# Mixed attention and feed-forward layers ending in a routed mixture of experts

A Trainium2 kernel in Tile, and a series of changes to it. Each change is traced through the code, then its result is given.

The residual stream `xb` stays in SBUF for all 1024 tokens, and each layer adds to it in turn through matmuls into PSUM tags `mm`, `tp` and `acc`, with weights staged in `stg` slots and activations in the `acts` tags. Routing picks eight experts per token, gives each choice a row in `slots`, and scatters the normalised tile `h` into the DRAM table `hs`, which holds 64 × 192 = 12288 zero-filled rows. The expert loop takes two experts at a time: it loads 384 rows as `hb`, computes the gated feed-forward and stores `yb` into the same rows of `ysd`. The gathers then fetch each token's eight rows from `ysd` and add them with weights `w8`; choices beyond `CAP` point at the zero row `NROWS` and are handled under `tc.If(rv > 0)`. Tile derives the semaphores from tile accesses, except among the scatters, which are declared independent, and each `hb` load is tied to every scatter by hand.

## The kernel

This version passes the check below.

~~~python
from contextlib import ExitStack
import numpy as np
import concourse.bacc as bacc
import concourse.bass as bass
import concourse.tile as tile
from concourse import mybir
from concourse._compat import with_exitstack
from concourse.bass_utils import run_bass_kernel_spmd
from concourse.masks import make_identity
F32 = mybir.dt.float32
BF16 = mybir.dt.bfloat16
I32 = mybir.dt.int32
AF = mybir.ActivationFunctionType
ALU = mybir.AluOpType
AX = mybir.AxisListType
P = 128
B, S, D = 4, 256, 256
NTOK = B * S
NT = NTOK // P
CH = 512
NCH = NTOK // CH
TPC = CH // P
LN_EPS = 1e-5
QEPS = 1e-5
ROUND = 1.5 * 2.0**23
E0, VOCAB_PER_E0 = 4, 12500 // 4
I0 = 768
H1, DH1 = 8, 32
I1 = 704
I2 = 1024
H3, HD3, R3, QC3, KVC3, LOOKBACK = 16, 128, 64, 96, 64, 8
NEG = 1e30
E3, I3, K3 = 64, 96, 8
GU_GROUP, DN_GROUP = 4, 8
CAP = 192
RPP = 2 * CAP // P
NROWS = E3 * CAP
def chunks_of(n):
    return [(i, min(P, n - i)) for i in range(0, n, P)]
@with_exitstack
def model(ctx: ExitStack, tc: tile.TileContext, a: dict, out: bass.AP):
    nc = tc.nc
    PSUM = bass.MemoryType.PSUM
    const = ctx.enter_context(tc.tile_pool(name="const", bufs=1))
    psum = ctx.enter_context(tc.tile_pool(name="psum", bufs=2, space=PSUM))
    small = ctx.enter_context(tc.tile_pool(name="small", bufs=6))
    before_experts = ExitStack()
    stage = before_experts.enter_context(tc.tile_pool(name="stage", bufs=8))
    acts = before_experts.enter_context(tc.tile_pool(name="acts", bufs=2))
    dram = ctx.enter_context(tc.tile_pool(name="dram", bufs=1, space=bass.MemoryType.DRAM))
    def ps_mm(shape, name):
        return psum.tile(shape, F32, tag="mm", name=name, bufs=4)
    def ps_tp(shape, name, dtype=F32):
        return psum.tile(shape, dtype, tag="tp", name=name, bufs=2)
    def ps_acc(shape, name):
        return psum.tile(shape, F32, tag="acc", name=name, bufs=2)
    def staged(parts, cols, name):
        t = stage.tile([P, 2048], F32, tag="stg", name=name)
        return t[:parts, :cols]
    def act2(shape, name, dtype=F32):
        return acts.tile(shape, dtype, tag="act2", name=name, bufs=12)
    def act4(shape, name):
        return acts.tile(shape, F32, tag="act4", name=name, bufs=8)
    def scal(n, name):
        return small.tile([P, n], F32, tag=f"s{n}", name=name)
    xb = [const.tile([P, 2, D], F32, tag=f"x{b}", name=f"x{b}") for b in range(B)]
    def x_t(t):
        return xb[t // 2][:, t % 2, :]
    for b in range(B):
        nc.sync.dma_start(xb[b], a["x"][b].rearrange("(h p) d -> p h d", p=P))
    ctxT = const.tile([P, 2, NTOK], F32, tag="ctxT", name="ctxT")
    nc.scalar.dma_start(ctxT, a["ctxT"].rearrange("(c p) r -> p c r", p=P))
    ids = const.tile([P, 2 * NT], I32, tag="ids", name="ids")
    nc.sync.dma_start(ids, a["ids"])
    ident = const.tile([P, P], F32, tag="ident", name="ident")
    make_identity(nc, ident)
    identb = const.tile([P, P], BF16, tag="identb", name="identb")
    nc.vector.tensor_copy(identb, ident)
    ones = const.tile([P, P], F32, tag="ones", name="ones")
    nc.gpsimd.memset(ones, 1.0)
    mhalf = const.tile([P, 1], F32, tag="mhalf", name="mhalf")
    nc.gpsimd.memset(mhalf, -0.5)
    w0 = []
    for name in ("w0_gate", "w0_up"):
        t = staged(P, 2 * I0, name)
        nc.sync.dma_start(
            t.rearrange("p (c i) -> p c i", c=2), a[name].rearrange("(c p) i -> p c i", p=P)
        )
        w0.append(t)
    t = staged(P, 6 * D, "w0_down")
    nc.sync.dma_start(
        t.rearrange("p (c d) -> p c d", c=6), a["w0_down"].rearrange("(c p) d -> p c d", p=P)
    )
    w0.append(t)
    sc0 = const.tile([P, 12], F32, tag="sc0", name="sc0")
    nc.sync.dma_start(sc0, a["w0_scales"])
    def row_bcast(name, n):
        t = const.tile([P, n], F32, tag=name, name=name)
        nc.sync.dma_start(t, a[name].partition_broadcast(P))
        return t
    dsc0 = row_bcast("w0_dscale", D)
    cx = const.tile([P, NT, D], F32, tag="cx", name="cx")
    nc.sync.dma_start(cx, a["ctx"].rearrange("b (h p) d -> p (b h) d", p=P))
    hs = dram.tile([NROWS, D], F32, tag="hs", name="hs")
    ysd = dram.tile([NROWS + 1, D], F32, tag="ysd", name="ysd")
    zero = const.tile([P, D], F32, tag="zero", name="zero")
    nc.gpsimd.memset(zero, 0.0)
    nc.sync.dma_start(
        hs[:, :].rearrange("(p j) d -> p j d", p=P),
        zero.unsqueeze(1).to_broadcast([P, NROWS // P, D]),
    )
    nc.sync.dma_start(ysd[NROWS:, :], zero[:1, :])
    def layernorm(t, pool=None):
        st = small.tile([P, 6], F32, tag="bst", name="bst")
        nc.vector.bn_stats(st, x_t(t))
        mv = scal(2, "mv")
        nc.vector.bn_aggr(mv, st)
        rstd = scal(1, "rstd")
        nc.gpsimd.tensor_scalar(rstd, mv[:, 1:2], LN_EPS, None, ALU.add)
        nc.gpsimd.tensor_tensor(rstd, rstd, mhalf, ALU.pow)
        h = (pool or acts).tile([P, D], F32, tag="h", name="h", bufs=2 if pool else 4)
        nc.vector.tensor_scalar(h, x_t(t), mv[:, 0:1], rstd, ALU.subtract, ALU.mult)
        return h
    def ln_transposed(c):
        hT = act4([P, 2, CH], "hT")
        for k in range(TPC):
            h = layernorm(c * TPC + k)
            tp = ps_tp([P, 2, P], "tp_h")
            for dc in range(2):
                nc.tensor.transpose(tp[:, dc, :], h[:, dc * P : (dc + 1) * P], ident)
            nc.scalar.copy(hT[:, :, k * P : (k + 1) * P], tp)
        return hT
    def add_to_x(t, y):
        nc.vector.tensor_add(x_t(t), y, x_t(t))
    def softmax_rows(e, s, rows, scale):
        nb = scal(rows, "nb")
        nc.vector.tensor_reduce(nb, s, AX.X, ALU.max, negate=True)
        if scale != 1.0:
            nc.gpsimd.tensor_scalar(nb, nb, scale, None, ALU.mult)
        tot = scal(rows, "tot")
        for r in range(rows):
            nc.scalar.activation(
                e[:, r, :], s[:, r, :], AF.Exp, bias=nb[:, r : r + 1], scale=scale,
                accum_out=tot[:, r : r + 1],
            )
        inv = scal(rows, "inv")
        nc.vector.reciprocal(inv, tot)
        for r in range(rows):
            nc.vector.tensor_scalar_mul(e[:, r, :], e[:, r, :], inv[:, r : r + 1])
    def fp8_round(w):
        m = act4(w.shape, "q8")
        nc.vector.tensor_scalar(
            m.bitcast(I32), w.bitcast(I32), 0x7F800000, None, ALU.bitwise_and
        )
        nc.vector.tensor_scalar(m, m, 2.0**-6, 1.5 * 2.0**20, ALU.max, ALU.mult)
        nc.vector.tensor_add(w, w, m)
        nc.vector.tensor_sub(w, w, m)
        nc.vector.tensor_scalar(m, w, 1.1 * 2.0**119, 0.0, ALU.mult, ALU.mult)
        nc.gpsimd.tensor_add(w, w, m)
    def ternary(parts, n_weights, name):
        ab = scal(len(parts), name + "_ab")
        nc.gpsimd.memset(ab, 0.0)
        for k, (w, _) in enumerate(parts):
            nc.vector.tensor_reduce(
                ab[: w.shape[0], k : k + 1], w, AX.X, ALU.add, apply_absolute_value=True
            )
        ps = ps_acc([P, len(parts)], "ps_ab")
        nc.tensor.matmul(ps, ones, ab, start=True, stop=True)
        mean = const.tile([P, 1], F32, tag=name + "_m", name=name + "_m")
        nc.vector.tensor_reduce(mean, ps, AX.X, ALU.add)
        nc.vector.tensor_scalar(mean, mean, 1.0 / n_weights, QEPS, ALU.mult, ALU.max)
        inv = scal(1, name + "_i")
        nc.vector.reciprocal(inv, mean)
        for w, q in parts:
            r = inv[: w.shape[0]]
            nc.vector.tensor_scalar(w, w, r, 1.0, ALU.mult, ALU.min)
            nc.vector.tensor_scalar(w, w, -1.0, ROUND, ALU.max, ALU.add)
            nc.vector.tensor_scalar(q, w, ROUND, None, ALU.subtract)
        return mean
    def quantise(src, n, c_w):
        am = scal(1, "am")
        nc.vector.tensor_reduce(am, src, AX.X, ALU.max, apply_absolute_value=True)
        nc.vector.tensor_scalar(am, am, QEPS, None, ALU.max)
        s = scal(1, "qs")
        nc.vector.reciprocal(s, am)
        nc.vector.tensor_scalar(s, s, 127.0, None, ALU.mult)
        big = act4([P, n], "qbig")
        nc.vector.tensor_scalar(big, src, s, ROUND, ALU.mult, ALU.add)
        q = act2([P, n], "q", BF16)
        nc.vector.tensor_scalar(q, big, ROUND, None, ALU.subtract)
        back = []
        for c in c_w:
            k = scal(1, "qb")
            nc.vector.tensor_scalar(k, am, c, 1.0 / 127.0, ALU.mult, ALU.mult)
            back.append(k)
        return q, back
    def transposed_bf16(q, n):
        cs = chunks_of(n)
        tp = ps_tp([P, len(cs), P], "tp_q", BF16)
        qT = act2([P, len(cs), P], "qT", BF16)
        for k, (o, w) in enumerate(cs):
            nc.tensor.transpose(tp[:w, k, :], q[:, o : o + w], identb)
        full = n // P
        nc.scalar.copy(qT[:, :full, :], tp[:, :full, :])
        if n % P:
            nc.scalar.copy(qT[: n % P, full, :], tp[: n % P, full, :])
        return qT
    idf = const.tile([P, 2 * NT], F32, tag="idf", name="idf")
    nc.vector.tensor_copy(idf, ids)
    emask = const.tile([P, E0, NT], F32, tag="emask", name="emask")
    for e in range(E0):
        lo, hi = float(e * VOCAB_PER_E0), float((e + 1) * VOCAB_PER_E0)
        m = emask[:, e, :]
        if e == 0:
            nc.vector.tensor_scalar(m, idf[:, :NT], hi, None, ALU.is_lt)
        elif e == E0 - 1:
            nc.vector.tensor_scalar(m, idf[:, :NT], lo, None, ALU.is_ge)
        else:
            below = scal(NT, "below")
            nc.vector.tensor_scalar(below, idf[:, :NT], hi, None, ALU.is_lt)
            nc.vector.scalar_tensor_tensor(m, idf[:, :NT], lo, below, ALU.is_ge, ALU.mult)
    def ctx_rows(dc, b, o, n):
        return ctxT[:, dc, b * S + o : b * S + o + n]
    for c in range(NCH):
        hT = ln_transposed(c)
        for e in range(E0):
            gu = act4([P, 2, CH], "gu0")
            for fc in range(2):
                ps = ps_mm([P, CH], "ps_p")
                for dc in range(2):
                    nc.tensor.matmul(
                        ps, ctx_rows(dc, e, fc * P, P), hT[:, dc, :],
                        start=dc == 0, stop=dc == 1,
                    )
                g = act2([P, CH], "g0")
                nc.scalar.activation(g, ps, AF.Silu)
                nc.vector.tensor_mul(gu[:, fc, :], ps, g)
            for k in range(TPC):
                t = c * TPC + k
                y = ps_acc([P, D], "ps_y")
                for fc in range(2):
                    nc.tensor.matmul(
                        y, gu[:, fc, k * P : (k + 1) * P], ctx_rows(fc, e, 0, D),
                        start=fc == 0, stop=fc == 1,
                    )
                nc.vector.scalar_tensor_tensor(
                    x_t(t), y, emask[:, e, t : t + 1], x_t(t), ALU.mult, ALU.add
                )
    for w in w0:
        for half in range(2):
            n = w.shape[1] // 2
            fp8_round(w[:, half * n : (half + 1) * n])
    wg0 = w0[0].rearrange("p (c i) -> p c i", c=2)
    wu0 = w0[1].rearrange("p (c i) -> p c i", c=2)
    wd0 = w0[2].rearrange("p (c d) -> p c d", c=6)
    st1 = []
    for name in ("w1_1", "w1_3"):
        t = staged(P, 2 * I1, name)
        nc.sync.dma_start(
            t.rearrange("p (c i) -> p c i", c=2), a[name].rearrange("(c p) i -> p c i", p=P)
        )
        st1.append(t)
    t = staged(P, 6 * D, "w1_2")
    nc.sync.dma_start(
        t[:, : 5 * D].rearrange("p (c d) -> p c d", c=5),
        a["w1_2"][: 5 * P].rearrange("(c p) d -> p c d", p=P),
    )
    nc.sync.dma_start(t[: I1 - 5 * P, 5 * D :], a["w1_2"][5 * P :])
    st1.append(t)
    for c in range(NCH):
        hT = ln_transposed(c)
        fuse = [act4([P, 2, CH], "fuse") for _ in range(3)]
        for ic in range(6):
            pg, pu = ps_mm([P, CH], "ps_g"), ps_mm([P, CH], "ps_u")
            for ps, w in ((pg, wg0), (pu, wu0)):
                for dc in range(2):
                    nc.tensor.matmul(
                        ps, w[:, dc, ic * P : (ic + 1) * P], hT[:, dc, :],
                        start=dc == 0, stop=dc == 1,
                    )
            g = act2([P, CH], "g1")
            nc.scalar.activation(g, pg, AF.Silu, scale=sc0[:, ic : ic + 1])
            nc.vector.scalar_tensor_tensor(
                fuse[ic // 2][:, ic % 2, :], pu, sc0[:, 6 + ic : 7 + ic], g, ALU.mult, ALU.mult
            )
        for k in range(TPC):
            y = ps_acc([P, D], "ps_y")
            for ic in range(6):
                nc.tensor.matmul(
                    y, fuse[ic // 2][:, ic % 2, k * P : (k + 1) * P], wd0[:, ic, :],
                    start=ic == 0, stop=ic == 5,
                )
            ys = acts.tile([P, D], F32, tag="ys", name="ys", bufs=2)
            nc.vector.tensor_mul(ys, y, dsc0)
            nc.gpsimd.tensor_add(x_t(c * TPC + k), ys, x_t(c * TPC + k))
    q1 = [const.tile([P, 2 * I1], BF16, tag=f"q1{k}", name=f"q1{k}") for k in range(2)]
    q12 = const.tile([P, 6 * D], BF16, tag="q12", name="q12")
    mean1 = [ternary([(st1[k], q1[k])], I1 * D, f"t1{k}") for k in range(2)]
    lastp = I1 - 5 * P
    mean12 = ternary(
        [(st1[2][:, : 5 * D], q12[:, : 5 * D]), (st1[2][:lastp, 5 * D :], q12[:lastp, 5 * D :])],
        I1 * D, "t12",
    )
    w2x = {}
    w2_all = staged(P, 8 * D, "w2_all").rearrange("p (w c e) -> p w c e", w=4, c=2)
    for k, name in enumerate(("w2_q", "w2_k", "w2_v", "w2_o")):
        w2x[name] = w2_all[:, k]
        nc.sync.dma_start(w2x[name], a[name].rearrange("(c p) e -> p c e", p=P))
    st2 = []
    for name, c in (("w2_gate", 2), ("w2_val", 2), ("w2_out", 8)):
        t = staged(P, 2 * I2, name)
        nc.sync.dma_start(
            t.rearrange("p (c i) -> p c i", c=c), a[name].rearrange("(c p) i -> p c i", p=P)
        )
        st2.append(t)
    b2g, b2v, b2o = row_bcast("b2_gate", I2), row_bcast("b2_val", I2), row_bcast("b2_out", D)
    for t in range(NT):
        b, half = t // 2, t % 2
        h = layernorm(t)
        o = ps_acc([P, S], "ps_o")
        for j in range(P // DH1):
            r = slice(j * DH1, (j + 1) * DH1)
            s = ps_mm([P, 2, S], "ps_s")
            for mt in range(2):
                nc.tensor.matmul(
                    s[:, mt, :], h[r, mt * P : (mt + 1) * P], cx[r, t, :], start=True, stop=True
                )
            e = act2([P, 2, S], "e1")
            softmax_rows(e, s, 2, DH1**-0.5)
            tp = ps_tp([P, 2, S], "tp_e")
            for n in range(2):
                for mt in range(2):
                    nc.tensor.transpose(
                        tp[:, n, mt * P : (mt + 1) * P], e[:, mt, n * P : (n + 1) * P], ident
                    )
            eT = act2([P, 2, S], "eT1")
            nc.scalar.copy(eT, tp)
            for n in range(2):
                nc.tensor.matmul(
                    o[r, :], ctx_rows(n, b, half * P + j * DH1, DH1), eT[:, n, :],
                    start=n == 0, stop=n == 1,
                )
        add_to_x(t, o)
    for t in range(NT):
        h = layernorm(t)
        q, (k1, k3) = quantise(h, D, mean1)
        qT = transposed_bf16(q, D)
        gv = []
        for w, n in ((q1[0], "g"), (q1[1], "u")):
            pair = []
            for nh in range(2):
                ps = ps_mm([P, I1 // 2], "ps_" + n)
                for dc in range(2):
                    o = dc * I1 + nh * (I1 // 2)
                    nc.tensor.matmul(
                        ps, qT[:, dc, :], w[:, o : o + I1 // 2], start=dc == 0, stop=dc == 1
                    )
                pair.append(ps)
            gv.append(pair)
        hh = act4([P, I1], "hh1")
        for nh in range(2):
            cols = slice(nh * (I1 // 2), (nh + 1) * (I1 // 2))
            g = act2([P, I1 // 2], "g2")
            nc.scalar.activation(g, gv[0][nh], AF.Silu, scale=k1)
            nc.vector.scalar_tensor_tensor(hh[:, cols], gv[1][nh], k3, g, ALU.mult, ALU.mult)
        q, (k2,) = quantise(hh, I1, [mean12])
        qT = transposed_bf16(q, I1)
        y = ps_acc([P, D], "ps_y")
        cs = chunks_of(I1)
        for k, (_, w) in enumerate(cs):
            nc.tensor.matmul(
                y, qT[:w, k, :], q12[:w, k * D : (k + 1) * D],
                start=k == 0, stop=k == len(cs) - 1,
            )
        nc.vector.scalar_tensor_tensor(x_t(t), y, k2, x_t(t), ALU.mult, ALU.add)
    q2 = [const.tile([P, 2 * I2], BF16, tag=f"q2{k}", name=f"q2{k}") for k in range(3)]
    mean2 = [ternary([(st2[k], q2[k])], I2 * D, f"t2{k}") for k in range(3)]
    w3 = {}
    for name, cols in (("w3_kvc", KVC3), ("w3_dq", QC3)):
        w3[name] = const.tile([P, 2, cols], F32, tag=name, name=name)
        nc.sync.dma_start(w3[name], a[name].rearrange("(c p) e -> p c e", p=P))
    for name in ("w3_kr", "w3_krot"):
        w3[name] = const.tile([KVC3, R3], F32, tag=name, name=name)
        nc.sync.dma_start(w3[name], a[name])
    rope = const.tile([P, 2, S], F32, tag="rope", name="rope")
    nc.sync.dma_start(rope[KVC3:, :, :], a["rope"])
    wq3 = staged(QC3, H3 * P, "wq3").rearrange("c (h k) -> c h k", h=H3)
    nc.sync.dma_start(wq3[:, :, KVC3:], a["w3_qr"].rearrange("c (h r) -> c h r", h=H3))
    wrot3 = const.tile([QC3, H3, R3], F32, tag="wrot3", name="wrot3")
    nc.sync.dma_start(wrot3, a["w3_qrot"].rearrange("c (h r) -> c h r", h=H3))
    uqT = staged(P, H3 * QC3, "w3_uqT").rearrange("p (h c) -> p h c", h=H3)
    nc.sync.dma_start(uqT, a["w3_uqT"])
    kv_st = staged(P, 2 * H3 * KVC3, "w3_ukvT")
    ukT = kv_st[:, : H3 * KVC3].rearrange("p (h c) -> p h c", h=H3)
    uvT = kv_st[:, H3 * KVC3 :].rearrange("p (h c) -> p h c", h=H3)
    nc.sync.dma_start(ukT, a["w3_ukT"])
    nc.sync.dma_start(uvT, a["w3_uvT"])
    wo3 = []
    for k in range(2):
        t = staged(P, 8 * D, f"w3_o{k}").rearrange("p (h e) -> p h e", h=8)
        nc.sync.dma_start(
            t, a["w3_o"][k * 8 * HD3 : (k + 1) * 8 * HD3].rearrange("(h p) e -> p h e", p=HD3)
        )
        wo3.append(t)
    gate3 = const.tile([P, 2, E3], F32, tag="gate3", name="gate3")
    nc.sync.dma_start(gate3, a["w3_gate"].rearrange("(c p) e -> p c e", p=P))
    for c in range(NCH):
        hT = ln_transposed(c)
        qk = []
        for name in ("w2_q", "w2_k"):
            dst = act4([P, 2, CH], name + "T")
            for ec in range(2):
                ps = ps_mm([P, CH], "ps_qk")
                for dc in range(2):
                    nc.tensor.matmul(
                        ps, w2x[name][:, dc, ec * P : (ec + 1) * P], hT[:, dc, :],
                        start=dc == 0, stop=dc == 1,
                    )
                nc.scalar.copy(dst[:, ec, :], ps)
            qk.append(dst)
        qT, kT = qk
        vn = act4([P, TPC, D], "vn")
        for k in range(TPC):
            ps = ps_acc([P, D], "ps_v")
            for dc in range(2):
                nc.tensor.matmul(
                    ps, hT[:, dc, k * P : (k + 1) * P], w2x["w2_v"][:, dc, :],
                    start=dc == 0, stop=dc == 1,
                )
            nc.vector.tensor_copy(vn[:, k, :], ps)
        for bb in range(CH // S):
            b, o = c * (CH // S) + bb, bb * S
            eT = act4([P, 4, S], "eT2")
            for qt in range(2):
                s = ps_mm([P, 1, 2 * S], "ps_s2")
                for half in range(2):
                    for ec in range(2):
                        keys = kT[:, ec, o : o + S] if half else ctx_rows(ec, b, 0, S)
                        nc.tensor.matmul(
                            s[:, 0, half * S : (half + 1) * S],
                            qT[:, ec, o + qt * P : o + (qt + 1) * P], keys,
                            start=ec == 0, stop=ec == 1,
                        )
                e = act2([P, 1, 2 * S], "e2")
                softmax_rows(e, s, 1, D**-0.5)
                tp = ps_tp([P, 4, P], "tp_e2")
                for kc in range(4):
                    nc.tensor.transpose(tp[:, kc, :], e[:, 0, kc * P : (kc + 1) * P], ident)
                nc.scalar.copy(eT[:, :, qt * P : (qt + 1) * P], tp)
            po = ps_mm([P, 2, S], "ps_oT")
            for ec in range(2):
                for kc in range(4):
                    v = cx[:, 2 * b + kc, :] if kc < 2 else vn[:, 2 * bb + kc - 2, :]
                    nc.tensor.matmul(
                        po[:, ec, :], v[:, ec * P : (ec + 1) * P], eT[:, kc, :],
                        start=kc == 0, stop=kc == 3,
                    )
            oT = act2([P, 2, S], "oT")
            nc.vector.tensor_copy(oT, po)
            for qt in range(2):
                y = ps_acc([P, D], "ps_y")
                for ec in range(2):
                    nc.tensor.matmul(
                        y, oT[:, ec, qt * P : (qt + 1) * P], w2x["w2_o"][:, ec, :],
                        start=ec == 0, stop=ec == 1,
                    )
                add_to_x(2 * b + qt, y)
    for t in range(NT):
        h = layernorm(t)
        q, (kg, kv) = quantise(h, D, mean2[:2])
        qT = transposed_bf16(q, D)
        hh = act4([P, I2], "hh2")
        for nh in range(2):
            cols = slice(nh * CH, (nh + 1) * CH)
            pre = []
            for w, k, bias in ((q2[0], kg, b2g), (q2[1], kv, b2v)):
                ps = ps_mm([P, CH], "ps_gv")
                for dc in range(2):
                    o = dc * I2 + nh * CH
                    nc.tensor.matmul(
                        ps, qT[:, dc, :], w[:, o : o + CH], start=dc == 0, stop=dc == 1
                    )
                g = act2([P, CH], "g3")
                nc.vector.scalar_tensor_tensor(g, ps, k, bias[:, cols], ALU.mult, ALU.add)
                pre.append(g)
            nc.scalar.activation(pre[0], pre[0], AF.Silu)
            nc.gpsimd.tensor_mul(hh[:, cols], pre[0], pre[1])
        q, (ko,) = quantise(hh, I2, mean2[2:])
        qT = transposed_bf16(q, I2)
        y = ps_acc([P, D], "ps_y")
        for k in range(8):
            nc.tensor.matmul(
                y, qT[:, k, :], q2[2][:, k * D : (k + 1) * D], start=k == 0, stop=k == 7
            )
        ys = acts.tile([P, D], F32, tag="ys", name="ys", bufs=2)
        nc.vector.scalar_tensor_tensor(ys, y, ko, b2o, ALU.mult, ALU.add)
        nc.gpsimd.tensor_add(x_t(t), ys, x_t(t))
    for g in range(2):
        ps = ps_mm([QC3, 8, KVC3], "ps_A")
        for k in range(8):
            nc.tensor.matmul(
                ps[:, k, :], uqT[:, g * 8 + k, :], ukT[:, g * 8 + k, :], start=True, stop=True
            )
        nc.vector.tensor_copy(wq3[:, g * 8 : (g + 1) * 8, :KVC3], ps)
    bo3 = staged(P, H3 // 2 * D, "bo3").rearrange("p (h e) -> p h e", h=H3 // 2)
    for hp in range(H3 // 2):
        ps = ps_acc([P, D], "ps_B")
        for k in range(2):
            hd = 2 * hp + k
            nc.tensor.matmul(
                ps[k * KVC3 : (k + 1) * KVC3, :], uvT[:, hd, :], wo3[hd // 8][:, hd % 8, :],
                start=True, stop=True,
            )
        nc.scalar.copy(bo3[:, hp, :], ps)
    kcat = const.tile([P, NTOK], F32, tag="kcat", name="kcat")
    kvc = const.tile([P, NT, KVC3], F32, tag="kvc", name="kvc")
    lat, rot = slice(0, KVC3), slice(KVC3, P)
    def rotated(dst, raw, turned):
        parts = []
        for k, src in enumerate((raw, turned)):
            t = act2([P, CH // S, S], "rt")
            nc.vector.tensor_mul(
                t[rot],
                src[rot, :].rearrange("p (b s) -> p b s", s=S),
                rope[rot, k, :].unsqueeze(1).to_broadcast([R3, CH // S, S]),
            )
            parts.append(t)
        nc.gpsimd.tensor_add(dst.rearrange("p (b s) -> p b s", s=S), parts[0][rot], parts[1][rot])
    for c in range(NCH):
        cols = slice(c * CH, (c + 1) * CH)
        ps = ps_mm([P, CH], "ps_kv")
        for dc in range(2):
            nc.tensor.matmul(
                ps[lat, :], w3["w3_kvc"][:, dc, :], ctxT[:, dc, cols], start=dc == 0, stop=dc == 1
            )
        nc.scalar.copy(kcat[lat, cols], ps[lat, :])
        raw, turned = ps_mm([P, CH], "ps_kr"), ps_mm([P, CH], "ps_kt")
        nc.tensor.matmul(raw[rot, :], w3["w3_kr"], kcat[lat, cols], start=True, stop=True)
        nc.tensor.matmul(turned[rot, :], w3["w3_krot"], kcat[lat, cols], start=True, stop=True)
        rotated(kcat[rot, cols], raw, turned)
    for t in range(NT):
        ps = ps_acc([P, KVC3], "ps_kvc")
        for dc in range(2):
            nc.tensor.matmul(
                ps, ctxT[:, dc, t * P : (t + 1) * P], w3["w3_kvc"][:, dc, :],
                start=dc == 0, stop=dc == 1,
            )
        nc.vector.tensor_copy(kvc[:, t, :], ps)
    kpos_i = const.tile([P, S], I32, tag="kpos_i", name="kpos_i")
    nc.gpsimd.iota(kpos_i, pattern=[[1, S]], base=0, channel_multiplier=0)
    kpos = const.tile([P, S], F32, tag="kpos", name="kpos")
    nc.vector.tensor_copy(kpos, kpos_i)
    wmask = staged(P, NT * S, "wmask").rearrange("p (t k) -> p t k", t=NT)
    for t in range(NT):
        d = acts.tile([P, S], F32, tag="ys", name="d", bufs=2)
        nc.vector.tensor_scalar(d, kpos, idf[:, NT + t : NT + t + 1], None, ALU.subtract)
        m = wmask[:, t, :]
        nc.vector.tensor_scalar(m, d, 0.0, None, ALU.is_le)
        nc.vector.scalar_tensor_tensor(m, d, float(-LOOKBACK), m, ALU.is_ge, ALU.mult)
        nc.vector.tensor_scalar(m, m, 1.0, NEG, ALU.subtract, ALU.mult)
    for c in range(NCH):
        hT = ln_transposed(c)
        ps = ps_mm([QC3, CH], "ps_qc")
        for dc in range(2):
            nc.tensor.matmul(
                ps, w3["w3_dq"][:, dc, :], hT[:, dc, :], start=dc == 0, stop=dc == 1
            )
        qc = act2([QC3, CH], "qc")
        nc.scalar.copy(qc, ps)
        uT = [act4([P, 2, CH], "uT") for _ in range(H3 // 4)]
        for hd in range(H3):
            raw, turned = ps_mm([P, CH], "ps_q"), ps_mm([P, CH], "ps_qt")
            nc.tensor.matmul(raw, wq3[:, hd, :], qc, start=True, stop=True)
            nc.tensor.matmul(turned[rot, :], wrot3[:, hd, :], qc, start=True, stop=True)
            qcat = act2([P, CH], "qcat")
            nc.scalar.copy(qcat[lat, :], raw[lat, :])
            rotated(qcat[rot, :], raw, turned)
            ur = slice((hd % 2) * KVC3, (hd % 2 + 1) * KVC3)
            for bb in range(CH // S):
                b, o = c * (CH // S) + bb, bb * S
                s = ps_mm([P, 2, S], "ps_s3")
                for qt in range(2):
                    nc.tensor.matmul(
                        s[:, qt, :], qcat[:, o + qt * P : o + (qt + 1) * P],
                        kcat[:, b * S : (b + 1) * S], start=True, stop=True,
                    )
                e = act2([P, 2, S], "e3")
                nc.vector.scalar_tensor_tensor(
                    e, s, (HD3 + R3) ** -0.5, wmask[:, 2 * b : 2 * b + 2, :], ALU.mult, ALU.add
                )
                softmax_rows(e, e, 2, 1.0)
                tp = ps_tp([P, 2, S], "tp_e3")
                for kc in range(2):
                    for qt in range(2):
                        nc.tensor.transpose(
                            tp[:, kc, qt * P : (qt + 1) * P], e[:, qt, kc * P : (kc + 1) * P], ident
                        )
                eT = act2([P, 2, S], "eT3")
                nc.scalar.copy(eT, tp)
                pu = ps_acc([P, S], "ps_u3")
                for kc in range(2):
                    nc.tensor.matmul(
                        pu[ur, :], kvc[:, 2 * b + kc, :], eT[:, kc, :], start=kc == 0, stop=kc == 1
                    )
                nc.scalar.copy(uT[hd // 4][ur, hd // 2 % 2, o : o + S], pu[ur, :])
        for k in range(TPC):
            y = ps_acc([P, D], "ps_y")
            for hp in range(H3 // 2):
                nc.tensor.matmul(
                    y, uT[hp // 2][:, hp % 2, k * P : (k + 1) * P], bo3[:, hp, :],
                    start=hp == 0, stop=hp == H3 // 2 - 1,
                )
            add_to_x(c * TPC + k, y)
    tri = const.tile([P, P], BF16, tag="tri", name="tri")
    nc.gpsimd.memset(tri, 1.0)
    nc.gpsimd.affine_select(
        out=tri, in_=tri, pattern=[[1, P]], compare_op=ALU.is_gt, fill=0.0, base=0,
        channel_multiplier=-1,
    )
    onesb = const.tile([P, P], BF16, tag="onesb", name="onesb")
    nc.gpsimd.memset(onesb, 1.0)
    first_i = const.tile([P, E3], I32, tag="first_i", name="first_i")
    nc.gpsimd.iota(first_i, pattern=[[-CAP, E3]], base=NROWS, channel_multiplier=0)
    first = const.tile([P, E3], F32, tag="first", name="first")
    nc.vector.tensor_copy(first, first_i)
    sel = const.tile([P, NT, E3], BF16, tag="sel", name="sel")
    rwo = const.tile([P, NT, E3], F32, tag="rwo", name="rwo")
    w8 = const.tile([P, NT, K3], F32, tag="w8", name="w8")
    slots = const.tile([P, NT, K3], I32, tag="slots", name="slots")
    over = const.tile([P, NT], F32, tag="over", name="over")
    puts = []
    for c in range(NCH):
        hT = act4([P, 2, CH], "hT")
        for k in range(TPC):
            t = c * TPC + k
            h = layernorm(t)
            tp = ps_tp([P, 2, P], "tp_h")
            for dc in range(2):
                nc.tensor.transpose(tp[:, dc, :], h[:, dc * P : (dc + 1) * P], ident)
            nc.scalar.copy(hT[:, :, k * P : (k + 1) * P], tp)
            ps = ps_acc([P, E3], "ps_l")
            for dc in range(2):
                nc.tensor.matmul(
                    ps, hT[:, dc, k * P : (k + 1) * P], gate3[:, dc, :],
                    start=dc == 0, stop=dc == 1,
                )
            lg = acts.tile([P, E3], F32, tag="lg", name="lg", bufs=2)
            nc.vector.tensor_copy(lg, ps)
            top = scal(K3, "top")
            nc.vector.max(top, lg)
            rest = acts.tile([P, E3], F32, tag="rest", name="rest", bufs=2)
            nc.vector.match_replace(rest, top, lg, -3.0e38)
            nc.vector.tensor_tensor(sel[:, t, :], rest, lg, ALU.not_equal)
            pos = ps_acc([P, E3], "ps_pos")
            for u in range(t + 1):
                nc.tensor.matmul(
                    pos, onesb if u < t else tri, sel[:, u, :], start=u == 0, stop=u == t
                )
            ok = acts.tile([P, E3], F32, tag="ok", name="ok", bufs=2)
            nc.vector.scalar_tensor_tensor(ok, pos, float(CAP), sel[:, t, :], ALU.is_lt, ALU.mult)
            v = acts.tile([P, E3], F32, tag="v", name="v", bufs=2)
            nc.vector.tensor_sub(v, first, pos)
            nc.vector.tensor_mul(v, v, ok)
            v8 = scal(K3, "v8")
            nc.vector.max(v8, v)
            nc.vector.tensor_scalar(
                slots[:, t, :], v8, -1.0, float(NROWS), ALU.mult, ALU.add
            )
            for j in range(K3):
                put = nc.gpsimd.indirect_dma_start(
                    out=hs[:, :],
                    out_offset=bass.IndirectOffsetOnAxis(ap=slots[:, t, j : j + 1], axis=0),
                    in_=h, in_offset=None, bounds_check=NROWS - 1, oob_is_err=False,
                )
                tc.declare_no_dep(put.ins, group="put", reason="distinct rows")
                tc.add_to_no_dep_group("put", put.ins)
                puts.append(put.ins)
            nb = scal(1, "nb1")
            nc.vector.tensor_scalar(nb, top[:, 0:1], -1.0, None, ALU.mult)
            nc.scalar.activation(lg, lg, AF.Exp, bias=nb)
            nc.vector.tensor_mul(lg, lg, sel[:, t, :])
            tot = scal(1, "tot1")
            nc.vector.tensor_reduce(tot, lg, AX.X, ALU.add)
            nc.vector.reciprocal(tot, tot)
            nc.vector.tensor_scalar_mul(lg, lg, tot)
            nc.vector.tensor_mul(ok, lg, ok)
            nc.vector.tensor_sub(rwo[:, t, :], lg, ok)
            nc.vector.tensor_reduce(over[:, t : t + 1], rwo[:, t, :], AX.X, ALU.max)
            eq = act2([P, K3, E3], "eq")
            nc.vector.tensor_tensor(
                eq, v.unsqueeze(1).to_broadcast([P, K3, E3]),
                v8.unsqueeze(2).to_broadcast([P, K3, E3]), ALU.is_equal,
            )
            nc.vector.tensor_mul(eq, eq, ok.unsqueeze(1).to_broadcast([P, K3, E3]))
            nc.vector.tensor_reduce(w8[:, t, :], eq, AX.X, ALU.add)
    before_experts.close()
    moe = ctx.enter_context(tc.tile_pool(name="moe", bufs=2, reuse_waits="tile"))
    def moe_tile(shape, tag, bufs):
        return moe.tile(shape, F32, tag=tag, name=tag, bufs=bufs)
    for p in range(E3 // 2):
        e = 2 * p
        if e % DN_GROUP == 0:
            dn = moe_tile([I3, DN_GROUP, D], "dn", 3)
            nc.sync.dma_start(dn, a["w3_dn"][:, e : e + DN_GROUP, :])
        if e % GU_GROUP == 0:
            gu = moe_tile([P, GU_GROUP, 4, I3], "gu3", 6)
            nc.sync.dma_start(gu, a["w3_gu"][:, e : e + GU_GROUP, :, :])
        rows = slice(e * CAP, (e + 2) * CAP)
        hb = moe_tile([P, RPP, D], "hb", 4)
        ld = nc.sync.dma_start(
            hb.rearrange("p j d -> p (j d)"), hs[rows, :].rearrange("(p j) d -> p (j d)", p=P)
        )
        for put in puts:
            tc.add_manual_dep(
                ld.ins, put.name,
                mybir.DependencyInfo(mybir.DependencyClass.Sync, mybir.DependencyReason.DATA),
                reason="the table is whole",
            )
        hbT = moe_tile([P, 2, RPP, P], "hbT", 2)
        for dc in range(2):
            tp = ps_tp([P, RPP, P], "tp_hb")
            for j in range(RPP):
                nc.tensor.transpose(tp[:, j, :], hb[:, j, dc * P : (dc + 1) * P], ident)
            (nc.vector.tensor_copy if dc else nc.scalar.copy)(hbT[:, dc], tp)
        pg, pu = ps_mm([I3, 2, RPP, P // 2], "ps_g3"), ps_mm([I3, 2, RPP, P // 2], "ps_u3")
        for k, ps in enumerate((pg, pu)):
            for i in range(2):
                for dc in range(2):
                    nc.tensor.matmul(
                        ps[:, i], gu[:, (e + i) % GU_GROUP, 2 * k + dc, :],
                        hbT[:, dc, :, i * (P // 2) : (i + 1) * (P // 2)],
                        start=dc == 0, stop=dc == 1,
                    )
        g = moe_tile([I3, 2, RPP, P // 2], "g4", 2)
        nc.scalar.activation(g, pg, AF.Silu)
        act = moe_tile([I3, 2, RPP, P // 2], "act3", 2)
        nc.vector.tensor_mul(act, pu, g)
        yb = moe_tile([P, RPP, D], "yb", 3)
        for js in ((0, 1), (2,)):
            y = ps_acc([P, len(js), D], "ps_y")
            for k, j in enumerate(js):
                for i in range(2):
                    nc.tensor.matmul(
                        y[i * (P // 2) : (i + 1) * (P // 2), k], act[:, i, j, :],
                        dn[:, (e + i) % DN_GROUP, :], start=True, stop=True,
                    )
            (nc.vector.tensor_copy if js[0] else nc.scalar.copy)(yb[:, js[0] : js[-1] + 1], y)
        nc.gpsimd.dma_start(
            ysd[rows, :].rearrange("(p j) d -> p (j d)", p=P), yb.rearrange("p j d -> p (j d)")
        )
    ps = ps_acc([P, NT], "ps_over")
    nc.tensor.matmul(ps, ones, over, start=True, stop=True)
    left = scal(1, "left")
    nc.vector.tensor_reduce(left, ps, AX.X, ALU.add)
    left_i = small.tile([P, 1], I32, tag="left_i", name="left_i", bufs=1)
    nc.vector.tensor_scalar(left_i, left, 0.0, None, ALU.is_gt)
    rv = nc.values_load(left_i[0:1, 0:1], min_val=0, max_val=1)
    with tc.If(rv > 0):
        hTs = [moe_tile([P, 2, CH], "hT_left", 2) for _ in range(NCH)]
        for t in range(NT):
            h = layernorm(t, moe)
            tp = ps_tp([P, 2, P], "tp_h")
            for dc in range(2):
                nc.tensor.transpose(tp[:, dc, :], h[:, dc * P : (dc + 1) * P], ident)
            nc.scalar.copy(hTs[t // TPC][:, :, t % TPC * P : (t % TPC + 1) * P], tp)
        with tc.For_i(0, E3, 1) as e:
            dn = moe_tile([I3, D], "dn_left", 1)
            nc.sync.dma_start(dn, a["w3_dn"][:, bass.ds(e, 1), :].rearrange("p e d -> p (e d)"))
            gu = moe_tile([P, 4 * I3], "gu_left", 1)
            nc.sync.dma_start(gu, a["w3_gu"][:, bass.ds(e, 1), :, :].rearrange("p e k i -> p (e k i)"))
            for c in range(NCH):
                pg, pu = ps_mm([I3, CH], "ps_g3"), ps_mm([I3, CH], "ps_u3")
                for k, ps in enumerate((pg, pu)):
                    for dc in range(2):
                        o = (2 * k + dc) * I3
                        nc.tensor.matmul(
                            ps, gu[:, o : o + I3], hTs[c][:, dc, :], start=dc == 0, stop=dc == 1
                        )
                g = moe_tile([I3, CH], "g_left", 1)
                nc.scalar.activation(g, pg, AF.Silu)
                nc.vector.tensor_mul(g, pu, g)
                for k in range(TPC):
                    t = c * TPC + k
                    y = ps_acc([P, D], "ps_y")
                    nc.tensor.matmul(y, g[:, k * P : (k + 1) * P], dn, start=True, stop=True)
                    w = scal(1, "w_left")
                    nc.vector.tensor_copy(w, rwo[:, t, bass.ds(e, 1)])
                    nc.vector.scalar_tensor_tensor(x_t(t), y, w, x_t(t), ALU.mult, ALU.add)
    for t in range(NT):
        gat = moe_tile([P, K3 * D], "gat", 2)
        for j in range(K3):
            nc.gpsimd.indirect_dma_start(
                out=gat[:, j * D : (j + 1) * D], out_offset=None, in_=ysd[:, :],
                in_offset=bass.IndirectOffsetOnAxis(ap=slots[:, t, j : j + 1], axis=0),
                bounds_check=NROWS, oob_is_err=False,
            )
        for j in range(K3):
            nc.vector.scalar_tensor_tensor(
                x_t(t), gat[:, j * D : (j + 1) * D], w8[:, t, j : j + 1], x_t(t),
                ALU.mult, ALU.add,
            )
    finish(nc, xb, out)
def finish(nc, xb, out):
    for b in range(B):
        nc.sync.dma_start(out[b].rearrange("(h p) d -> p h d", p=P), xb[b])
def rope_tables():
    half = R3 // 2
    inv = (1.0 / np.float32(10000.0) ** (np.arange(half, dtype=np.float32) / np.float32(half)))
    ang = np.arange(S, dtype=np.float32)[None, :] * inv.astype(np.float32)[:, None]
    cos, sin = np.cos(ang), np.sin(ang)
    return np.stack(
        [np.concatenate([cos, cos]), np.concatenate([-sin, sin])], axis=1
    ).astype(np.float32)
def halves_swapped(w, n):
    r, c = w.shape
    return w.reshape(r, c // n, 2, n // 2)[:, :, ::-1].reshape(r, c)
def by_head_transposed(w, n_heads):
    return w.reshape(w.shape[0], n_heads, -1).transpose(2, 1, 0)
def laid_out(i):
    by_tile = lambda v: v.reshape(NT, P).T
    cols = lambda v: v.reshape(-1, P).T
    gu = np.stack([i["L3_ffn_gate_proj_w"], i["L3_ffn_up_proj_w"]])
    arrays = {
        "x": i["x"],
        "ctx": i["ctx_2048"],
        "ctxT": i["ctx_2048"].transpose(2, 0, 1).reshape(D, NTOK),
        "ids": np.concatenate([by_tile(i["itok_BxS_13_99985"]), by_tile(i["itok_BxS_0_1023"])], 1),
        "w0_gate": i["L0_ffn_gate_w"],
        "w0_up": i["L0_ffn_up_w"],
        "w0_down": i["L0_ffn_down_w"],
        "w0_scales": np.concatenate([cols(i["L0_ffn_gate_scale"]), cols(i["L0_ffn_up_scale"])], 1),
        "w0_dscale": i["L0_ffn_down_scale"],
        "w1_1": i["L1_ffn_w1"].T,
        "w1_3": i["L1_ffn_w3"].T,
        "w1_2": i["L1_ffn_w2"].T,
        "w2_q": i["L2_xattn_wq"].T,
        "w2_k": i["L2_xattn_wk"].T,
        "w2_v": i["L2_xattn_wv"].T,
        "w2_o": i["L2_xattn_wo"].T,
        "w2_gate": i["L2_ffn_gate_w"].T,
        "w2_val": i["L2_ffn_val_w"].T,
        "w2_out": i["L2_ffn_out_w"].T,
        "b2_gate": i["L2_ffn_gate_b"],
        "b2_val": i["L2_ffn_val_b"],
        "b2_out": i["L2_ffn_out_b"],
        "w3_kvc": i["L3_xattn_W_kvc"],
        "w3_dq": i["L3_xattn_W_dq"],
        "w3_kr": i["L3_xattn_W_kr"],
        "w3_krot": halves_swapped(i["L3_xattn_W_kr"], R3),
        "w3_qr": i["L3_xattn_W_qr"],
        "w3_qrot": halves_swapped(i["L3_xattn_W_qr"], R3),
        "w3_uqT": by_head_transposed(i["L3_xattn_W_uq"], H3),
        "w3_ukT": by_head_transposed(i["L3_xattn_W_uk"], H3),
        "w3_uvT": by_head_transposed(i["L3_xattn_W_uv"], H3),
        "w3_o": i["L3_xattn_W_o"],
        "w3_gate": i["L3_ffn_gate_w"],
        "w3_gu": gu.reshape(2, E3, 2, P, I3).transpose(3, 1, 0, 2, 4).reshape(P, E3, 4, I3),
        "w3_dn": i["L3_ffn_down_proj_w"].transpose(1, 0, 2),
        "rope": rope_tables(),
    }
    return {k: np.ascontiguousarray(v) for k, v in arrays.items()}
def kernel(**inputs):
    arrays = laid_out({k: np.asarray(v) for k, v in inputs.items()})
    nc = bacc.Bacc("TRN2", target_bir_lowering=False, num_devices=1)
    aps, in_map = {}, {}
    for name, v in arrays.items():
        in_map[f"in_{name}"] = v
        aps[name] = nc.dram_tensor(
            f"in_{name}", v.shape, mybir.dt.from_np(v.dtype), kind="ExternalInput"
        ).ap()
    out = nc.dram_tensor("out", (B, S, D), F32, kind="ExternalOutput").ap()
    with tile.TileContext(nc) as tc:
        model(tc, aps, out)
    r = run_bass_kernel_spmd(nc, [in_map], core_ids=[0])
    return r.results[0]["out"]
~~~

## The check

Each version is built for the chip and then run in the instruction-level simulator with its race detector on. The run must end, and the outputs must be finite and agree with the reference within bounds. A version can fail by a data race (a PSUM bank conflict among them), a semaphore race, a deadlock, NaN or inf, wrong values, a read of memory that it has not written, or a refusal by the build. The simulator fills memory that was never written with NaN and refuses most reads of bytes that still belong to an earlier tile. Tile gives a tile its slot at its first write; tiles of one tag take their slots in the order in which the code first writes them, while other ready work may be reordered; a deadlock over slots is found when the kernel is built.

## Change 1, to the kernel above

~~~diff
--- before.py
+++ after.py
@@ -42,11 +42,10 @@
     nc = tc.nc
     PSUM = bass.MemoryType.PSUM
     const = ctx.enter_context(tc.tile_pool(name="const", bufs=1))
+    stage = ctx.enter_context(tc.tile_pool(name="stage", bufs=8))
     psum = ctx.enter_context(tc.tile_pool(name="psum", bufs=2, space=PSUM))
     small = ctx.enter_context(tc.tile_pool(name="small", bufs=6))
-    before_experts = ExitStack()
-    stage = before_experts.enter_context(tc.tile_pool(name="stage", bufs=8))
-    acts = before_experts.enter_context(tc.tile_pool(name="acts", bufs=2))
+    acts = ctx.enter_context(tc.tile_pool(name="acts", bufs=2))
     dram = ctx.enter_context(tc.tile_pool(name="dram", bufs=1, space=bass.MemoryType.DRAM))
     def ps_mm(shape, name):
         return psum.tile(shape, F32, tag="mm", name=name, bufs=4)
@@ -110,7 +109,7 @@
         zero.unsqueeze(1).to_broadcast([P, NROWS // P, D]),
     )
     nc.sync.dma_start(ysd[NROWS:, :], zero[:1, :])
-    def layernorm(t, pool=None):
+    def layernorm(t):
         st = small.tile([P, 6], F32, tag="bst", name="bst")
         nc.vector.bn_stats(st, x_t(t))
         mv = scal(2, "mv")
@@ -118,7 +117,7 @@
         rstd = scal(1, "rstd")
         nc.gpsimd.tensor_scalar(rstd, mv[:, 1:2], LN_EPS, None, ALU.add)
         nc.gpsimd.tensor_tensor(rstd, rstd, mhalf, ALU.pow)
-        h = (pool or acts).tile([P, D], F32, tag="h", name="h", bufs=2 if pool else 4)
+        h = acts.tile([P, D], F32, tag="h", name="h", bufs=4)
         nc.vector.tensor_scalar(h, x_t(t), mv[:, 0:1], rstd, ALU.subtract, ALU.mult)
         return h
     def ln_transposed(c):
@@ -628,9 +627,10 @@
     w8 = const.tile([P, NT, K3], F32, tag="w8", name="w8")
     slots = const.tile([P, NT, K3], I32, tag="slots", name="slots")
     over = const.tile([P, NT], F32, tag="over", name="over")
-    puts = []
+    hTs, puts = [], []
     for c in range(NCH):
         hT = act4([P, 2, CH], "hT")
+        hTs.append(hT)
         for k in range(TPC):
             t = c * TPC + k
             h = layernorm(t)
@@ -693,20 +693,16 @@
             )
             nc.vector.tensor_mul(eq, eq, ok.unsqueeze(1).to_broadcast([P, K3, E3]))
             nc.vector.tensor_reduce(w8[:, t, :], eq, AX.X, ALU.add)
-    before_experts.close()
-    moe = ctx.enter_context(tc.tile_pool(name="moe", bufs=2, reuse_waits="tile"))
-    def moe_tile(shape, tag, bufs):
-        return moe.tile(shape, F32, tag=tag, name=tag, bufs=bufs)
     for p in range(E3 // 2):
         e = 2 * p
         if e % DN_GROUP == 0:
-            dn = moe_tile([I3, DN_GROUP, D], "dn", 3)
+            dn = staged(I3, DN_GROUP * D, "dn").rearrange("p (e d) -> p e d", e=DN_GROUP)
             nc.sync.dma_start(dn, a["w3_dn"][:, e : e + DN_GROUP, :])
         if e % GU_GROUP == 0:
-            gu = moe_tile([P, GU_GROUP, 4, I3], "gu3", 6)
+            gu = staged(P, GU_GROUP * 4 * I3, "gu3").rearrange("p (e k i) -> p e k i", e=GU_GROUP, k=4)
             nc.sync.dma_start(gu, a["w3_gu"][:, e : e + GU_GROUP, :, :])
         rows = slice(e * CAP, (e + 2) * CAP)
-        hb = moe_tile([P, RPP, D], "hb", 4)
+        hb = act4([P, RPP, D], "hb")
         ld = nc.sync.dma_start(
             hb.rearrange("p j d -> p (j d)"), hs[rows, :].rearrange("(p j) d -> p (j d)", p=P)
         )
@@ -716,7 +712,7 @@
                 mybir.DependencyInfo(mybir.DependencyClass.Sync, mybir.DependencyReason.DATA),
                 reason="the table is whole",
             )
-        hbT = moe_tile([P, 2, RPP, P], "hbT", 2)
+        hbT = act4([P, 2, RPP, P], "hbT")
         for dc in range(2):
             tp = ps_tp([P, RPP, P], "tp_hb")
             for j in range(RPP):
@@ -731,11 +727,11 @@
                         hbT[:, dc, :, i * (P // 2) : (i + 1) * (P // 2)],
                         start=dc == 0, stop=dc == 1,
                     )
-        g = moe_tile([I3, 2, RPP, P // 2], "g4", 2)
+        g = act2([I3, 2, RPP, P // 2], "g4")
         nc.scalar.activation(g, pg, AF.Silu)
-        act = moe_tile([I3, 2, RPP, P // 2], "act3", 2)
+        act = act2([I3, 2, RPP, P // 2], "act3")
         nc.vector.tensor_mul(act, pu, g)
-        yb = moe_tile([P, RPP, D], "yb", 3)
+        yb = act4([P, RPP, D], "yb")
         for js in ((0, 1), (2,)):
             y = ps_acc([P, len(js), D], "ps_y")
             for k, j in enumerate(js):
@@ -745,7 +741,7 @@
                         dn[:, (e + i) % DN_GROUP, :], start=True, stop=True,
                     )
             (nc.vector.tensor_copy if js[0] else nc.scalar.copy)(yb[:, js[0] : js[-1] + 1], y)
-        nc.gpsimd.dma_start(
+        nc.sync.dma_start(
             ysd[rows, :].rearrange("(p j) d -> p (j d)", p=P), yb.rearrange("p j d -> p (j d)")
         )
     ps = ps_acc([P, NT], "ps_over")
@@ -756,17 +752,10 @@
     nc.vector.tensor_scalar(left_i, left, 0.0, None, ALU.is_gt)
     rv = nc.values_load(left_i[0:1, 0:1], min_val=0, max_val=1)
     with tc.If(rv > 0):
-        hTs = [moe_tile([P, 2, CH], "hT_left", 2) for _ in range(NCH)]
-        for t in range(NT):
-            h = layernorm(t, moe)
-            tp = ps_tp([P, 2, P], "tp_h")
-            for dc in range(2):
-                nc.tensor.transpose(tp[:, dc, :], h[:, dc * P : (dc + 1) * P], ident)
-            nc.scalar.copy(hTs[t // TPC][:, :, t % TPC * P : (t % TPC + 1) * P], tp)
         with tc.For_i(0, E3, 1) as e:
-            dn = moe_tile([I3, D], "dn_left", 1)
+            dn = staged(I3, D, "dn")
             nc.sync.dma_start(dn, a["w3_dn"][:, bass.ds(e, 1), :].rearrange("p e d -> p (e d)"))
-            gu = moe_tile([P, 4 * I3], "gu_left", 1)
+            gu = staged(P, 4 * I3, "gu3")
             nc.sync.dma_start(gu, a["w3_gu"][:, bass.ds(e, 1), :, :].rearrange("p e k i -> p (e k i)"))
             for c in range(NCH):
                 pg, pu = ps_mm([I3, CH], "ps_g3"), ps_mm([I3, CH], "ps_u3")
@@ -776,7 +765,7 @@
                         nc.tensor.matmul(
                             ps, gu[:, o : o + I3], hTs[c][:, dc, :], start=dc == 0, stop=dc == 1
                         )
-                g = moe_tile([I3, CH], "g_left", 1)
+                g = act2([I3, CH], "g4")
                 nc.scalar.activation(g, pg, AF.Silu)
                 nc.vector.tensor_mul(g, pu, g)
                 for k in range(TPC):
@@ -787,7 +776,7 @@
                     nc.vector.tensor_copy(w, rwo[:, t, bass.ds(e, 1)])
                     nc.vector.scalar_tensor_tensor(x_t(t), y, w, x_t(t), ALU.mult, ALU.add)
     for t in range(NT):
-        gat = moe_tile([P, K3 * D], "gat", 2)
+        gat = staged(P, K3 * D, "gat")
         for j in range(K3):
             nc.gpsimd.indirect_dma_start(
                 out=gat[:, j * D : (j + 1) * D], out_offset=None, in_=ysd[:, :],
~~~

The change drops the `moe` pool, keeps `stage` and `acts` open to the end, serves the expert phase from their tags, reuses the router's `hT` tiles in the fallback, and stores `yb` from `nc.sync`. Two things are to be checked: whether `hb`, `hbT` and `yb` always find an `act4` slot while both `hTs` tiles stay live, and whether every `stg` tile fits and gets its slot.

The tag `act4` has eight slots of 4096 bytes. The two `hT` tiles in `hTs` keep two until the fallback matmuls, leaving six. Each of the 32 pairs takes three in the order `hb`, `hbT`, `yb`, of 3072 bytes each, so two pairs fit together. `hb` is released by its six transposes, `hbT` by the matmuls into `pg` and `pu`, `yb` by its store. Each release needs only tiles of the same or an earlier pair, so a later pair's wait always ends.

A `stg` slot holds 2048 floats. `dn` needs 8 × 256 = 2048, `gu` 4 × 4 × 96 = 1536 and `gat` 8 × 256 = 2048. When `dn` first asks, `wq3`, `bo3` and `wmask` are the longest-lived of the earlier tiles, and latent attention releases them without any expert tile. Afterwards each group of eight experts uses one `dn` and two `gu`, three of the eight slots, each freed by matmuls that need no `stg` tile of a later group.

No slot grows, so the pools stay at their earlier size. The gathers read `ysd[:, :]`, so Tile orders them after the `nc.sync` stores.

Verdict: it passes the check.

Result: the version passed the check.

## Change 2, on top of change 1

~~~diff
--- before.py
+++ after.py
@@ -100,15 +100,6 @@
     dsc0 = row_bcast("w0_dscale", D)
     cx = const.tile([P, NT, D], F32, tag="cx", name="cx")
     nc.sync.dma_start(cx, a["ctx"].rearrange("b (h p) d -> p (b h) d", p=P))
-    hs = dram.tile([NROWS, D], F32, tag="hs", name="hs")
-    ysd = dram.tile([NROWS + 1, D], F32, tag="ysd", name="ysd")
-    zero = const.tile([P, D], F32, tag="zero", name="zero")
-    nc.gpsimd.memset(zero, 0.0)
-    nc.sync.dma_start(
-        hs[:, :].rearrange("(p j) d -> p j d", p=P),
-        zero.unsqueeze(1).to_broadcast([P, NROWS // P, D]),
-    )
-    nc.sync.dma_start(ysd[NROWS:, :], zero[:1, :])
     def layernorm(t):
         st = small.tile([P, 6], F32, tag="bst", name="bst")
         nc.vector.bn_stats(st, x_t(t))
@@ -610,6 +601,11 @@
                     start=hp == 0, stop=hp == H3 // 2 - 1,
                 )
             add_to_x(c * TPC + k, y)
+    hs = dram.tile([NROWS, D], F32, tag="hs", name="hs")
+    ysd = dram.tile([NROWS + 1, D], F32, tag="ysd", name="ysd")
+    zero = const.tile([1, D], F32, tag="zero", name="zero")
+    nc.gpsimd.memset(zero, 0.0)
+    nc.sync.dma_start(ysd[NROWS:, :], zero)
     tri = const.tile([P, P], BF16, tag="tri", name="tri")
     nc.gpsimd.memset(tri, 1.0)
     nc.gpsimd.affine_select(
~~~

The change moves the creation of `hs` and `ysd` to just before routing, shrinks `zero` to one row, and drops the DMA that fills `hs` with zeros. Two things are to be checked: whether every `hs` row that an `hb` load reads has been written by then, and whether the last row of `ysd` is zero before the `gat` gathers read it.

After the diff the writers of `hs` are the scatters alone: `K3` = 8 for each of `NT` = 8 token tiles, 64 in all. Each sends 128 rows of `h`, so at most 64 × 128 = 8192 rows are written, fewer where a slot equals `NROWS` and is dropped. The table has `NROWS` = 12288 rows, so at least 4096 have no writer. `pos` counts up from 0 within an expert, which leaves the tail of its 192 rows empty wherever fewer than 192 tokens chose it.

The 32 loads take `rows = slice(e * CAP, (e + 2) * CAP)`, 384 rows each, and together read all 12288. `tc.add_manual_dep` holds each load behind all 64 scatters, but an order supplies no missing writer. Such a load reads memory never written, which the simulator holds as NaN. No value of `slots` names those rows; the load reads them all the same.

The last row of `ysd` is written from the cleared one-row `zero`, and the gathers' `in_=ysd[:, :]` overlaps that write, so this place holds. The `hb` loads come before the gathers and meet the NaN.

Verdict: it produces NaN or inf.

Result: the version produced NaN or inf.

~~~text
NonfiniteError: hs_5809 has 41728 nan elements, 42.44791666666667%
~~~

## Change 3, on top of change 1

~~~diff
--- before.py
+++ after.py
@@ -100,15 +100,6 @@
     dsc0 = row_bcast("w0_dscale", D)
     cx = const.tile([P, NT, D], F32, tag="cx", name="cx")
     nc.sync.dma_start(cx, a["ctx"].rearrange("b (h p) d -> p (b h) d", p=P))
-    hs = dram.tile([NROWS, D], F32, tag="hs", name="hs")
-    ysd = dram.tile([NROWS + 1, D], F32, tag="ysd", name="ysd")
-    zero = const.tile([P, D], F32, tag="zero", name="zero")
-    nc.gpsimd.memset(zero, 0.0)
-    nc.sync.dma_start(
-        hs[:, :].rearrange("(p j) d -> p j d", p=P),
-        zero.unsqueeze(1).to_broadcast([P, NROWS // P, D]),
-    )
-    nc.sync.dma_start(ysd[NROWS:, :], zero[:1, :])
     def layernorm(t):
         st = small.tile([P, 6], F32, tag="bst", name="bst")
         nc.vector.bn_stats(st, x_t(t))
@@ -610,6 +601,17 @@
                     start=hp == 0, stop=hp == H3 // 2 - 1,
                 )
             add_to_x(c * TPC + k, y)
+    hs = dram.tile([NROWS, D], F32, tag="hs", name="hs")
+    ysd = dram.tile([NROWS + 1, D], F32, tag="ysd", name="ysd")
+    zero = staged(P, 2048, "zero")
+    nc.gpsimd.memset(zero, 0.0)
+    n_zero = NROWS * D // (P * 2048)
+    for k in range(n_zero):
+        r = NROWS // n_zero
+        nc.sync.dma_start(
+            hs[k * r : (k + 1) * r, :].rearrange("(p j) d -> p (j d)", p=P), zero
+        )
+    nc.sync.dma_start(ysd[NROWS:, :], zero[:1, :D])
     tri = const.tile([P, P], BF16, tag="tri", name="tri")
     nc.gpsimd.memset(tri, 1.0)
     nc.gpsimd.affine_select(
@@ -627,7 +629,7 @@
     w8 = const.tile([P, NT, K3], F32, tag="w8", name="w8")
     slots = const.tile([P, NT, K3], I32, tag="slots", name="slots")
     over = const.tile([P, NT], F32, tag="over", name="over")
-    hTs, puts = [], []
+    hTs, scatters = [], []
     for c in range(NCH):
         hT = act4([P, 2, CH], "hT")
         hTs.append(hT)
@@ -667,14 +669,13 @@
                 slots[:, t, :], v8, -1.0, float(NROWS), ALU.mult, ALU.add
             )
             for j in range(K3):
-                put = nc.gpsimd.indirect_dma_start(
-                    out=hs[:, :],
-                    out_offset=bass.IndirectOffsetOnAxis(ap=slots[:, t, j : j + 1], axis=0),
-                    in_=h, in_offset=None, bounds_check=NROWS - 1, oob_is_err=False,
-                )
-                tc.declare_no_dep(put.ins, group="put", reason="distinct rows")
-                tc.add_to_no_dep_group("put", put.ins)
-                puts.append(put.ins)
+                scatters.append(
+                    nc.gpsimd.indirect_dma_start(
+                        out=hs[:, :],
+                        out_offset=bass.IndirectOffsetOnAxis(ap=slots[:, t, j : j + 1], axis=0),
+                        in_=h, in_offset=None, bounds_check=NROWS - 1, oob_is_err=False,
+                    )
+                )
             nb = scal(1, "nb1")
             nc.vector.tensor_scalar(nb, top[:, 0:1], -1.0, None, ALU.mult)
             nc.scalar.activation(lg, lg, AF.Exp, bias=nb)
@@ -706,12 +707,6 @@
         ld = nc.sync.dma_start(
             hb.rearrange("p j d -> p (j d)"), hs[rows, :].rearrange("(p j) d -> p (j d)", p=P)
         )
-        for put in puts:
-            tc.add_manual_dep(
-                ld.ins, put.name,
-                mybir.DependencyInfo(mybir.DependencyClass.Sync, mybir.DependencyReason.DATA),
-                reason="the table is whole",
-            )
         hbT = act4([P, 2, RPP, P], "hbT")
         for dc in range(2):
             tp = ps_tp([P, RPP, P], "tp_hb")
~~~

The change moves the zero fill of `hs` to just before routing, as twelve DMAs from a `stg` tile, and removes the no-dependency group on the scatters and the manual dependencies on `ld`. Two things are to be checked: whether `zero` can obtain a `stg` slot at that point, and whether tracked dependencies alone order fills before scatters and all scatters before each `hb` load.

`stg` has eight slots, and 17 tiles take the tag before `zero`. The first ten, `w0`, `st1`, `w2_all` and `st2`, are last read in layers that need nothing from routing. The other seven are `wq3`, `uqT`, `kv_st`, two for `wo3`, `bo3` and `wmask`. Even with all seven held, the eighth slot is there for `zero`. Its last readers are the fills and the `ysd` row write, so its release needs no `dn` or `gu`.

`n_zero` is 12288 × 256 / (128 × 2048) = 12 and `r` is 1024, so the fills write 12 × 1024 = 12288 rows. A scatter names `out=hs[:, :]`, the whole table. With no group declared, its write overlaps all 12 fills and every earlier scatter, so tracked write-after-write edges make it wait for their completion.

The 64 scatters thus form one chain. An `hb` load of `hs[rows, :]` overlaps the last scatter's range and waits for its completion, which implies the other 63 and the fills. Every row is written, and routed rows hold `h`.

Verdict: it passes the check.

Result: the version passed the check.

## Change 4, on top of change 3

~~~diff
--- before.py
+++ after.py
@@ -100,7 +100,16 @@
     dsc0 = row_bcast("w0_dscale", D)
     cx = const.tile([P, NT, D], F32, tag="cx", name="cx")
     nc.sync.dma_start(cx, a["ctx"].rearrange("b (h p) d -> p (b h) d", p=P))
-    def layernorm(t):
+    hs = dram.tile([NROWS, D], F32, tag="hs", name="hs")
+    ysd = dram.tile([NROWS + 1, D], F32, tag="ysd", name="ysd")
+    zero = const.tile([P, D], F32, tag="zero", name="zero")
+    nc.gpsimd.memset(zero, 0.0)
+    nc.sync.dma_start(
+        hs[:, :].rearrange("(p j) d -> p j d", p=P),
+        zero.unsqueeze(1).to_broadcast([P, NROWS // P, D]),
+    )
+    nc.sync.dma_start(ysd[NROWS:, :], zero[:1, :])
+    def layernorm(t, pool=None):
         st = small.tile([P, 6], F32, tag="bst", name="bst")
         nc.vector.bn_stats(st, x_t(t))
         mv = scal(2, "mv")
@@ -108,7 +117,7 @@
         rstd = scal(1, "rstd")
         nc.gpsimd.tensor_scalar(rstd, mv[:, 1:2], LN_EPS, None, ALU.add)
         nc.gpsimd.tensor_tensor(rstd, rstd, mhalf, ALU.pow)
-        h = acts.tile([P, D], F32, tag="h", name="h", bufs=4)
+        h = (pool or acts).tile([P, D], F32, tag="h", name="h", bufs=2 if pool else 4)
         nc.vector.tensor_scalar(h, x_t(t), mv[:, 0:1], rstd, ALU.subtract, ALU.mult)
         return h
     def ln_transposed(c):
~~~

The change adds an early creation and zero fill of `hs` and `ysd` ahead of the later one, with a `zero` tile in `const`, and gives `layernorm` an optional pool argument. Two things are to be checked: whether the later `hs` and `ysd` can be created and written under the tags of the early ones, and whether the added `const` tile still fits in SBUF.

The `dram` pool has `bufs=1`. The early `hs` has one accessor, the fill of 128 × 96 = 12288 rows, and the early `ysd` has one, its last-row write. Both depend only on the memset of the `const` tile `zero`. The names are bound anew before routing, so nothing later touches the early tiles, and they are released when those DMAs complete. The later `hs` is first written by its fill `k` = 0 and the later `ysd` by its last-row write. The 12 fills of 1024 rows then write the whole later `hs`.

With each tile rounded up to 32 bytes, `const` takes 79936 bytes per partition, the 1024 of `zero` included. `stage` takes 8 × 8192 = 65536. `acts` takes 12 × 2048 for `act2`, 8 × 4096 for `act4` and 8192 for its other tags, 65536 in all, and `small` takes 800. The sum is 211808, under the about 208 KiB that the Trainium skill's SBUF page calls usable.

Every call passes `layernorm` one argument, so `(pool or acts)` is `acts` with four `h` slots.

Verdict: it passes the check.

Result: the version passed the check.

## Change 5, to the kernel above

~~~diff
--- before.py
+++ after.py
@@ -745,7 +745,7 @@
                         dn[:, (e + i) % DN_GROUP, :], start=True, stop=True,
                     )
             (nc.vector.tensor_copy if js[0] else nc.scalar.copy)(yb[:, js[0] : js[-1] + 1], y)
-        nc.gpsimd.dma_start(
+        nc.sync.dma_start(
             ysd[rows, :].rearrange("(p j) d -> p (j d)", p=P), yb.rearrange("p j d -> p (j d)")
         )
     ps = ps_acc([P, NT], "ps_over")
~~~

The change issues the store of `yb` into `ysd` from the `nc.sync` queue instead of the `nc.gpsimd` queue. Two things are to be checked: whether the `gat` gathers issued from `nc.gpsimd` wait until every `ysd` store has landed, and whether the stores and the `hb`, `dn` and `gu` loads now sharing the `nc.sync` queue can proceed without a circular wait over slots.

Each of the 32 stores writes 384 rows of `ysd`, 12288 together, and the early DMA writes row `NROWS`. A gather names `in_=ysd[:, :]`, so it overlaps all 33 writes. Tile tracks that by tile access, whatever queue issues the store, and the `nc.gpsimd` gathers wait on the completion semaphores of the `nc.sync` stores. The Trainium skill's DMA page says that the full increment means the data has landed, so no gather reads early.

On the queue, the `hb` load of pair p waits for the slot of pair p − 4, freed by transposes; a `gu` waits for the sixth one before it and a `dn` for the third. A store waits for the two copies into its `yb`, which need `hb`, `gu` and `dn` of its own or an earlier group. `yb` of pair p waits for the store of pair p − 3.

Every wait therefore points to work earlier in the code. A store is not ready before the loads it rests on, so it cannot stand ahead of them on `nc.sync`, and no circle closes. The store is a plain float32 copy, which that queue can issue.

Verdict: it passes the check.

Result: the version passed the check.

## Change 6, on top of change 1

~~~diff
--- before.py
+++ after.py
@@ -610,6 +610,11 @@
                     start=hp == 0, stop=hp == H3 // 2 - 1,
                 )
             add_to_x(c * TPC + k, y)
+    hs = dram.tile([NROWS, D], F32, tag="hs", name="hs")
+    ysd = dram.tile([NROWS + 1, D], F32, tag="ysd", name="ysd")
+    zero = const.tile([1, D], F32, tag="zero", name="zero")
+    nc.gpsimd.memset(zero, 0.0)
+    nc.sync.dma_start(ysd[NROWS:, :], zero)
     tri = const.tile([P, P], BF16, tag="tri", name="tri")
     nc.gpsimd.memset(tri, 1.0)
     nc.gpsimd.affine_select(
~~~

The change creates `hs`, `ysd` and `zero` a second time just before routing, under the same tags, and writes only the last row of the new `ysd` there. Two things are to be checked: whether the second `zero` can take the single slot that the first `zero` held, and whether every row of the second `hs` is written before an `hb` load reads it.

The first `hs` is touched only by the early fill, the first `ysd` only by its last-row write, and the first `zero` by its memset and those two DMAs. All of that is early work that waits on nothing after it, so the single slot of the tag `zero` comes free. The second `zero`, `[1, D]`, fits the slot sized for `[P, D]`, and its memset follows the release. The second `zero` gets its slot.

From there the name `hs` means the second tile. Its writers are the 64 scatters, each with `out=hs[:, :]` and 128 rows of `h`, so at most 8192 of 12288 rows are written and at least 4096 are not. The early zeros were a write of the first tile, which is released; they are no write of the second.

The 32 `hb` loads read 384 rows each, the whole table, after all 64 scatters by `tc.add_manual_dep`. Rows past each expert's token count have no writer in this tile, and the simulator returns NaN for them. No value of `slots` names such a row, but the load reads it.

Verdict: it produces NaN or inf.

Result: the version produced NaN or inf.

~~~text
NonfiniteError: hs_5815 has 41728 nan elements, 42.44791666666667%
~~~

## Change 7, on top of change 5

~~~diff
--- before.py
+++ after.py
@@ -731,11 +731,11 @@
                         hbT[:, dc, :, i * (P // 2) : (i + 1) * (P // 2)],
                         start=dc == 0, stop=dc == 1,
                     )
-        g = moe_tile([I3, 2, RPP, P // 2], "g4", 2)
+        g = act2([I3, 2, RPP, P // 2], "g4")
         nc.scalar.activation(g, pg, AF.Silu)
-        act = moe_tile([I3, 2, RPP, P // 2], "act3", 2)
+        act = act2([I3, 2, RPP, P // 2], "act3")
         nc.vector.tensor_mul(act, pu, g)
-        yb = moe_tile([P, RPP, D], "yb", 3)
+        yb = act4([P, RPP, D], "yb")
         for js in ((0, 1), (2,)):
             y = ps_acc([P, len(js), D], "ps_y")
             for k, j in enumerate(js):
~~~

The change allocates the expert loop's `g` and `act` through `act2` and its `yb` through `act4`, instead of through `moe_tile`. Two things are to be checked: whether the `acts` pool is still open where these tiles are allocated, after `before_experts.close()`, and whether the bytes of `g`, `act` and `yb` stay disjoint from those of live `moe` tiles.

`acts` is entered as `before_experts.enter_context(tc.tile_pool(name="acts", bufs=2))`, and `act2` and `act4` both call `acts.tile(...)`. `before_experts.close()` stands after routing and before the `moe` pool is made, so it ends the contexts of `acts` and `stage`. The expert loop runs after it. In its first trip, with `p` = 0, `hb` and `hbT` come from `moe_tile` and `pg` and `pu` from `psum`, which `ctx` still holds open. Then `g = act2([I3, 2, RPP, P // 2], "g4")` asks a pool whose context has ended for a tile. The pool can serve none, and the build stops there.

The bytes come second. Once closed, `acts` gives its space back and `moe` is opened over the freed space, so `g`, `act` and `yb` have no region of their own beside the `moe` tiles. `act` through `act2` and `yb` through `act4` carry the same fault, but they stand after `g` in the loop body, so `g` is met first and no instruction is ever run.

Verdict: the build refuses it.

Result: the version was refused by the build.

~~~text
AssertionError: assertion failed: !self.released
  line 873, in kernel: model(tc, aps, out)
  line 734, in model: g = act2([I3, 2, RPP, P // 2], "g4")
  line 61, in act2: return acts.tile(shape, dtype, tag="act2", name=name, bufs=12)
~~~
